# A change to a kernel

A Trainium2 kernel in raw Bass. Each change is traced through the code before it is run; then its result is given, and at the end why.

## The inputs

The reference program's inputs, by name, type and shape:

~~~text
L0_attn_x: float32 [1, 1024, 256]
L0_attn_w_qkv: float32 [256, 768]
L0_attn_w_out: float32 [256, 256]
L0_attn_decay_param: float32 [16]
L0_ffn_router_w: float32 [8, 256]
L0_ffn_w_gate_up: float32 [8, 256, 1024]
L0_ffn_w_down: float32 [8, 512, 256]
L0_ffn_shared_gate_up: float32 [256, 1024]
L0_ffn_shared_down: float32 [512, 256]
~~~

## The kernel

This version passes the check below. Parts that the changes do not touch are left out, as marked.

~~~python
from contextlib import ExitStack
import concourse.bass as bass
from concourse import mybir
ALU = mybir.AluOpType
ACT = mybir.ActivationFunctionType
AX = mybir.AxisListType
F32 = mybir.dt.float32
F32R = mybir.dt.float32r
BF16 = mybir.dt.bfloat16
I32 = mybir.dt.int32
P = 128
HEADS = 16
EPS_LN = 1e-5
EPS_DEN = 1e-6
SLOTS = 144
HS = SLOTS // 2
WARM = 14
def build(nc, x, w_qkv, w_out, decay_param, router_w, w_gate_up, w_down, shared_gate_up, shared_down, out):
    _, T, D = x.shape
    E, _, F2 = w_gate_up.shape
    F = F2 // 2
    NT = T // P
    KC = D // P
    FC = F // P
    NH = T // 512
    TH = NT // NH
    HC = HEADS // KC
    HD = D // HEADS
    TILES = (T + E * (SLOTS - 1)) // SLOTS
    STEPS = (T - 1) // SLOTS
    ROWS = (TILES + 2) * SLOTS
    x_rows = x.rearrange("a (i p) d -> p (a i) d", p=P)
    out_rows = out.rearrange("a (i p) d -> p (a i) d", p=P)
    sorted_rows = nc.dram_tensor("sorted_rows", (ROWS, D), F32, kind="Internal").ap()
    rden_rows = nc.dram_tensor("rden_rows", (NT * D, P), F32, kind="Internal").ap()
    with ExitStack() as ctx:
        def sb(name, shape, dt):
            return ctx.enter_context(nc.sbuf_tensor(name, shape, dt))
        def sem(name):
            return ctx.enter_context(nc.semaphore(name))
        ident = sb("ident", [P, P], F32)
        before = sb("before", [P, P], BF16)
        ones = sb("ones", [P, P], BF16)
        eps = sb("eps", [P, 1], F32)
        root_eps = sb("root_eps", [P, 1], F32)
        head_of = sb("head_of", [P, HC], F32)
        spread = sb("spread", [HEADS, KC, P], F32)
        em = sb("em", [P, E], F32)
        em_int = sb("em_int", [P, E], I32)
        steps_int = sb("steps_int", [P, E, STEPS], I32)
        steps = sb("steps", [P, E, STEPS], F32)
        restart = sb("restart", [P, E, NT], F32)
        ones8 = sb("ones8", [P, E], F32)
        ZK = 16
        ZW = ROWS * D // P // ZK
        zeros = sb("zeros", [P, ZW], F32)
        x_sb = sb("x_sb", [P, NT, D], F32)
        xn = sb("xn", [P, NT, D], F32)
        bn = sb("bn", [P, NT, 6], F32)
        mv = sb("mv", [P, NT, 2], F32)
        ve = sb("ve", [P, NT], F32)
        sd = sb("sd", [P, NT], F32)
        rs = sb("rs", [P, NT], F32)
        rt = sb("rt", [P, NT], F32)
        rstd = sb("rstd", [P, NT], F32)
        shift = sb("shift", [P, NT], F32)
        xT_hi = sb("xT_hi", [P, KC, T], F32R)
        xT_lo = sb("xT_lo", [P, KC, T], F32R)
        router = sb("router", [E, D], F32)
        rT = sb("rT", [P, KC, 2, E], F32R)
        low_logits = sb("low_logits", [P, E, NT], F32)
        logits = sb("logits", [P, E, NT], F32)
        top = sb("top", [P, NT], F32)
        is_top = sb("is_top", [P, E, NT], F32)
        cand = sb("cand", [P, E, NT], F32)
        first = sb("first", [P, NT], F32)
        chosen = sb("chosen", [P, E, NT], BF16)
        upto = sb("upto", [P, E, NT], F32)
        pos = sb("pos", [P, E, NT], F32)
        over = sb("over", [P, E, STEPS], F32)
        tiles_of = sb("tiles_of", [P, E], F32)
        tiles_one = sb("tiles_one", [P, E], F32)
        tiles_upto = sb("tiles_upto", [P, E], F32)
        base = sb("base", [P, E], F32)
        slot = sb("slot", [P, NT], F32)
        slot_row = sb("slot_row", [P, NT], I32)
        plan = sb("plan", [1, E], I32)
        gexp = sb("gexp", [P, NT], F32)
        gone = sb("gone", [P, NT], F32)
        gate = sb("gate", [P, NT], F32)
        wqkv = sb("wqkv", [P, KC, 3 * D], F32)
        wqkv_hi = sb("wqkv_hi", [P, KC, 3 * D], F32R)
# ... lines 93 to 102 left out
        kv_sb = sb("kv_sb", [P, 512], F32)
        q_sb = sb("q_sb", [P, KC, T], F32)
        ksum = sb("ksum", [P, KC, T], F32)
        kvsum = sb("kvsum", [P, KC, T], F32)
        den = sb("den", [P, NT * HEADS], F32)
        rden = sb("rden", [P, NT * HEADS], F32)
# ... lines 109 to 114 left out
        sdn = sb("sdn", [P, FC, D], F32)
        hT_hi = [sb(f"hT_hi{n}", [P, FC, 512], F32R) for n in range(NH)]
        hT_lo = [sb(f"hT_lo{n}", [P, FC, 512], F32R) for n in range(NH)]
        gu = [sb(f"gu{p}", [P, KC, F2], F32) for p in range(2)]
        dn = [sb(f"dn{p}", [P, FC, D], F32) for p in range(2)]
        yT = sb("yT", [P, KC, SLOTS], F32)
        yrow = sb("yrow", [HS, 2, D], F32)
        early = wqkv[:, :, :].rearrange("p c n -> p (c n)")
        xg = early[0:HS, 0:2 * D].rearrange("p (j d) -> p j d", j=2)
        xgT = k_sb[:, 0:KC * SLOTS].rearrange("p (c s) -> p c s", c=KC)
        hr = early[:, 2 * D:2 * D + FC * SLOTS].rearrange("p (f s) -> p f s", f=FC)
        lrow = early[0:2 * E, 0:T].rearrange("p (n t) -> p n t", n=NH)
        second_hi = wqkv_hi[:, :, :].rearrange("p c n -> p (c n)")
        second_lo = wqkv_lo[:, :, :].rearrange("p c n -> p (c n)")
        sdn_hi = second_hi[:, 0:FC * D].rearrange("p (f d) -> p f d", f=FC)
        sdn_lo = second_lo[:, 0:FC * D].rearrange("p (f d) -> p f d", f=FC)
        wout_hi = second_hi[:, FC * D:(FC + KC) * D].rearrange("p (c d) -> p c d", c=KC)
        wout_lo = second_lo[:, FC * D:(FC + KC) * D].rearrange("p (c d) -> p c d", c=KC)
        h_sb = sgu[:, 0, :].rearrange("p (b t) -> p b t", b=2)
        act_sb = rz
        silu_sb = [early[:, 2 * D:].rearrange("p (b t) -> p b t", b=2), rz]
        rspread = ksum
        y_tok = q_sb[:, :, :].rearrange("p c (j d) -> p (c j) d", d=D)
        ps = ctx.enter_context(nc.psum_tensor("ps", [P, 8, 512], F32))
        ROUTE = 6
        logit_ps = ps[:, 7, 0:NT * 2 * E].rearrange("p (i h e) -> p h e i", h=2, e=E)
        rank_ps = ps[:, ROUTE, 128:128 + NT * E]
        count_ps = ps[:, ROUTE, 192:192 + NT * E]
        s_x = [sem(f"s_x{n}") for n in range(2 * NH)]
        s_router = sem("s_router")
        s_dec = sem("s_dec")
        s_wqkv = sem("s_wqkv")
        s_wout = sem("s_wout")
        s_sgu = sem("s_sgu")
        s_sdn = sem("s_sdn")
        s_gu = [sem(f"s_gu{p}") for p in range(2)]
        s_dn = [sem(f"s_dn{p}") for p in range(2)]
        s_zero = sem("s_zero")
        s_const = sem("s_const")
        s_var = sem("s_var")
        s_sd = sem("s_sd")
# ... lines 156 to 167 left out
        s_top = sem("s_top")
        s_gexp = sem("s_gexp")
        s_chosen = sem("s_chosen")
        s_rank = sem("s_rank")
# ... lines 172 to 177 left out
        s_wlo = sem("s_wlo")
        s_dece = sem("s_dece")
        s_dech = sem("s_dech")
        s_decp = sem("s_decp")
        s_qkv = sem("s_qkv")
        s_er = sem("s_er")
        s_kv = sem("s_kv")
        s_q = sem("s_q")
        s_qmin = sem("s_qmin")
        s_qk = sem("s_qk")
        s_den = sem("s_den")
        s_rden = sem("s_rden")
        s_rdT = sem("s_rdT")
        s_rdTc = sem("s_rdTc")
        s_rdram = sem("s_rdram")
        s_spread = sem("s_spread")
        s_att = sem("s_att")
        s_atth = sem("s_atth")
        s_attl = sem("s_attl")
# ... lines 197 to 218 left out
        s_gather = sem("s_gather")
# ... lines 220 to 222 left out
        s_out = sem("s_out")
        s_dve = sem("s_dve")
        block = ctx.enter_context(nc.Block())
        gu_dram = w_gate_up.rearrange("e (c p) n -> e p c n", p=P)
        dn_dram = w_down.rearrange("e (c p) n -> e p c n", p=P)
        gate_bank = [4, 0, 2, 4] + [2, 0, 4, 2]
        def three(o, w_hi, w_lo, m_hi, m_lo, start, stop):
            nc.tensor.matmul(o, w_hi, m_hi, start=start, stop=False)
            nc.tensor.matmul(o, w_hi, m_lo, start=False, stop=False)
            return nc.tensor.matmul(o, w_lo, m_hi, start=False, stop=stop)
        @block.sync
        def _(sp):
            for n in range(2 * NH):
                two = slice(2 * n, 2 * n + 2)
                sp.dma_start(x_sb[:, two, :], x_rows[:, two, :]).then_inc(s_x[n], 16)
            sp.dma_start(router[:, :], router_w).then_inc(s_router, 16)
            sp.dma_start(dec_in[:, :], decay_param.rearrange("(h o) -> h o", o=1)).then_inc(s_dec, 16)
            sp.dma_start(wqkv[:, :, :], w_qkv.rearrange("(c p) n -> p c n", p=P)).then_inc(s_wqkv, 16)
            sp.wait_ge(s_wqkv, 16)
            sp.dma_start(sgu[:, :, :], shared_gate_up.rearrange("(c p) n -> p c n", p=P)).then_inc(s_sgu, 16)
            sp.wait_ge(s_const, 1)
            sp.dma_start(sorted_rows.rearrange("r d -> (r d)").rearrange("(p k w) -> p k w", p=P, k=ZK),
                         zeros[:, :].unsqueeze(1).broadcast_to([P, ZK, ZW])).then_inc(s_zero, 16)
            sp.dma_start(sdn[:, :, :], shared_down.rearrange("(c p) n -> p c n", p=P)).then_inc(s_sdn, 16)
            sp.dma_start(wout[:, :, :], w_out.rearrange("(c p) n -> p c n", p=P)).then_inc(s_wout, 16)
            for e in range(2):
                sp.dma_start(gu[e][:, :, :], gu_dram[e]).then_inc(s_gu[e], 16)
                sp.dma_start(dn[e][:, :, :], dn_dram[e]).then_inc(s_dn[e], 16)
            def refill(i, p):
                done = sp.value_load(plan[0:1, bass.ds(2 * i + p, 1)], min_val=1, max_val=TILES)
                sp.wait_ge(s_gup, 2 * done)
                sp.dma_start(gu[p][:, :, :], gu_dram[bass.ds(2 * i + (p + 2), 1)].rearrange("e p c n -> p (e c) n")).then_inc(s_gu[p], 16)
                sp.wait_ge(s_down, done)
                sp.dma_start(dn[p][:, :, :], dn_dram[bass.ds(2 * i + (p + 2), 1)].rearrange("e p c n -> p (e c) n")).then_inc(s_dn[p], 16)
            sp.wait_ge(s_scatter, 16 * NT)
            sp.wait_ge(s_wlo, 3)
            sp.dma_start(xg, sorted_rows[SLOTS:2 * SLOTS, :].rearrange("(j p) d -> p j d", p=HS)).then_inc(s_xg0, 16)
            sp.wait_ge(s_rdTc, 1)
            sp.dma_start(rden_rows.rearrange("(q d) t -> q d t", d=HD), rdT[:, :].unsqueeze(1).broadcast_to([NT * HEADS, HD, P])).then_inc(s_rdram, 16)
            sp.wait_ge(s_plan, 1)
            with sp.Fori(0, E // 2 - 1) as i:
                for p in range(2):
                    refill(i, p)
            sp.wait_ge(s_rdram, 16)
            for c in range(KC):
                sp.dma_start(rspread[:, c, :].rearrange("p (i t) -> p i t", i=NT),
                             rden_rows.rearrange("(i c p) t -> c p i t", c=KC, p=P)[c]).then_inc(s_spread, 16)
            for i in range(NT):
                sp.wait_ge(s_fin, i + 1)
                sp.dma_start(out_rows[:, i, :], x_sb[:, i, :]).then_inc(s_out, 16)
            sp.wait_ge(s_out, 16 * NT)
        @block.gpsimd
        def _(pool):
            pool.memset(eps[:, :], EPS_LN)
            pool.memset(zeros[:, :], 0.0).then_inc(s_const, 1)
            pool.memset(ident[:, :], 0.0).then_inc(s_const, 1)
            pool.memset(ones[:, :], 1.0).then_inc(s_const, 1)
            pool.memset(head_of[:, :], 1.0).then_inc(s_const, 1)
            pool.memset(spread[:, :, :], 1.0).then_inc(s_const, 1)
            pool.wait_ge(s_const, 5)
            pool.affine_select(out=ident[:, :], in_=ident[:, :], compare_op=ALU.not_equal, fill=1.0,
                               base=0, pattern=[[-1, P]], channel_multiplier=1).then_inc(s_const, 1)
            pool.affine_select(out=before[:, :], in_=ones[:, :], compare_op=ALU.is_gt, fill=0.0,
                               base=0, pattern=[[1, P]], channel_multiplier=-1).then_inc(s_const, 1)
            pool.affine_select(out=head_of[:, :], in_=head_of[:, :], compare_op=ALU.is_ge, fill=0.0,
                               base=0, pattern=[[-HD, HC]], channel_multiplier=1).then_inc(s_const, 1)
            pool.affine_select(out=spread[:, :, :], in_=spread[:, :, :], compare_op=ALU.is_ge, fill=0.0,
                               base=0, pattern=[[P, KC], [1, P]], channel_multiplier=-HD).then_inc(s_const, 1)
            pool.wait_ge(s_const, 9)
            pool.affine_select(out=head_of[:, :], in_=head_of[:, :], compare_op=ALU.is_ge, fill=0.0,
                               base=HD - 1, pattern=[[HD, HC]], channel_multiplier=-1).then_inc(s_const, 1)
            pool.affine_select(out=spread[:, :, :], in_=spread[:, :, :], compare_op=ALU.is_ge, fill=0.0,
                               base=HD - 1, pattern=[[-P, KC], [-1, P]], channel_multiplier=HD).then_inc(s_const, 1)
            pool.iota(em_int[:, :], pattern=[[1, E]], base=-E, channel_multiplier=0).then_inc(s_const, 1)
            pool.iota(steps_int[:, :, :], pattern=[[0, E], [SLOTS, STEPS]], base=SLOTS,
                      channel_multiplier=0).then_inc(s_const, 1)
            pool.memset(restart[:, :, :], 1.0).then_inc(s_const, 1)
            pool.memset(ones8[:, :], 1.0).then_inc(s_const, 1)
            pool.memset(yT[:, :, :], 0.0).then_inc(s_yT, 1)
            pool.memset(yrow[:, :, :], 0.0).then_inc(s_yrow, 1)
            pool.wait_ge(s_const, 15)
            pool.memset(restart[:, :, 0:1], 0.0).then_inc(s_const, 1)
            pool.tensor_copy(em[:, :], em_int[:, :]).then_inc(s_const, 1)
            pool.tensor_copy(steps[:, :, :], steps_int[:, :, :]).then_inc(s_const, 1)
            for k, j in enumerate((1, 2, 0)):
                if k == 0:
                    pool.wait_ge(s_whk, 1)
                else:
                    pool.wait_ge(s_whi, k)
                cols = slice(j * D, (j + 1) * D)
                pool.tensor_tensor(wqkv_lo[:, :, cols], wqkv[:, :, cols], wqkv_hi[:, :, cols].bitcast(F32), ALU.subtract).then_inc(s_wlo, 1)
            for k in range(4):
                pool.wait_ge(s_shi, k + 1)
                c, cols = k // 2, slice((k % 2) * F, (k % 2 + 1) * F)
                pool.tensor_tensor(sgu_lo[:, c, cols], sgu[:, c, cols], sgu_hi[:, c, cols].bitcast(F32), ALU.subtract).then_inc(s_slo, 1)
            pool.wait_ge(s_zero, 16)
            pool.wait_ge(s_yrow, 1)
            pool.dma_start(sorted_rows[0:SLOTS, :].rearrange("(j p) d -> p j d", p=HS), yrow[:, :, :]).then_inc(s_ystore, 16)
            n, c = 0, 1
            pool.wait_ge(s_er, 4)
            pool.tensor_scalar(ez[:, 1, :], ez[:, 1, :], 1.0, None, ALU.min).then_inc(s_qmin, 1)
            pool.wait_ge(s_qmin, 1)
            pool.tensor_tensor(q_sb[:, c, n * 512:(n + 1) * 512], ez[:, 1, :], rz[:, 1, :], ALU.add).then_inc(s_q, 1)
            pool.wait_ge(s_slot, 1)
            for i in range(NT):
                pool.wait_ge(s_xs, i + 1)
                pool.indirect_dma_start(sorted_rows, bass.IndirectOffsetOnAxis(ap=slot_row[:, i:i + 1], axis=0),
                                        xn[:, i, :], None).then_inc(s_scatter, 16)
            pool.wait_ge(s_phi, 2)
            pool.tensor_tensor(wout_lo, wout[:, :, :], wout_hi.bitcast(F32), ALU.subtract).then_inc(s_plo, 1)
            pool.wait_ge(s_plan, 1)
            total = pool.value_load(plan[0:1, E - 1:E], min_val=E, max_val=TILES)
            with pool.Fori(0, total) as t:
                pool.wait_ge(s_xgT, t + 1)
                pool.dma_start(xg, sorted_rows[bass.ds(t * SLOTS + 2 * SLOTS, SLOTS), :].rearrange("(j p) d -> p j d", p=HS)).then_inc(s_xg, 16)
                pool.wait_ge(s_yrow, t + 2)
                pool.dma_start(sorted_rows[bass.ds(t * SLOTS, SLOTS), :].rearrange("(j p) d -> p j d", p=HS), yrow[:, :, :]).then_inc(s_ystore, 16)
            pool.wait_ge(s_yrow, total + 2)
            pool.dma_start(sorted_rows[bass.ds(total * SLOTS, SLOTS), :].rearrange("(j p) d -> p j d", p=HS), yrow[:, :, :]).then_inc(s_ystore, 16)
            pool.wait_ge(s_ystore, 16 * total + 32)
            pool.sem_inc(s_stored, 1)
            pool.wait_ge(s_stored, 1)
            for i in range(NT):
                pool.indirect_dma_start(y_tok[:, i, :], None, sorted_rows,
                                        bass.IndirectOffsetOnAxis(ap=slot_row[:, i:i + 1], axis=0)).then_inc(s_gather, 16)
            pool.wait_ge(s_gather, 16 * NT)
            pool.wait_ge(s_xg, 16 * total)
        @block.scalar
        def _(act):
            A = nc.scalar.activation
            def norm(n):
                act.wait_ge(s_rstd, n + 1)
                for i in (n * TH + 2, n * TH + 3):
                    A(xn[:, i, :], x_sb[:, i, :], ACT.Identity, scale=rstd[:, i:i + 1], bias=shift[:, i:i + 1]).then_inc(s_xna, 1)
            def x_hi(n):
                act.wait_ge(s_xT, TH * (n + 1))
                for c in range(KC):
                    A(xT_hi[:, c, n * 512:(n + 1) * 512], ps[:, 4 + c, :], ACT.Copy).then_inc(s_xhi, 1)
            act.wait_ge(s_const, 1)
            A(root_eps[:, :], eps[:, :], ACT.Sqrt)
            act.wait_ge(s_var, 1)
# ... lines 364 to 376 left out
            def scale_tokens(tiles):
                act.wait_ge(s_xT, NT)
                act.wait_ge(s_slot, 1)
                for i in tiles:
                    A(xn[:, i, :], xn[:, i, :], ACT.Identity, scale=gate[:, i:i + 1]).then_inc(s_xs, 1)
            for a in range(2 * NH):
                if a == 2:
                    act.wait_ge(s_top, 1)
                    A(gexp[:, :], top[:, :], ACT.Exp, scale=-1.0).then_inc(s_gexp, 1)
                for j, t in ((0, 3 * a), (1, 3 * a + 2)):
                    act.wait_ge(s_qkv, t + 1)
                    if a >= 1:
                        act.wait_ge((s_kv, s_q)[j], a)
                    A(ez[:, j, :], ps[:, t % 4, :], ACT.Exp)
                    A(rz[:, j, :], ps[:, t % 4, :], ACT.Relu).then_inc(s_er, 1)
                    if t == 0:
                        x_hi(1)
                    if t == 3:
                        act.wait_ge(s_wlo, 3)
                        act.wait_ge(s_lrow, NH)
                        A(lrow[:, 1, :], ps[0:2 * E, ROUTE, :], ACT.Copy).then_inc(s_lcopy, 1)
                    if t in (6, 8, 9):
# ... lines 399 to 404 left out
            def sorted_copy(done, bank):
                act.wait_ge(s_xgT, done)
                A(xgT, ps[:, bank, 0:KC * SLOTS].rearrange("p (c s) -> p c s", c=KC), ACT.Copy).then_inc(s_xgc, 1)
            def shared_silu(n):
                for f in range(FC + 1):
# ... lines 410 to 420 left out
                    if n == 1 and f < KC:
                        act.wait_ge(s_att, f + 1)
                        A(att_hi[:, f, :], kvsum[:, f, :], ACT.Copy).then_inc(s_atth, 1)
                    if n == 0 and f == FC:
                        sorted_copy(1, 7)
# ... lines 426 to 431 left out
            shared_silu(0)
            act.wait_ge(s_q, 2 * NH)
            act.wait_ge(s_plan, 1)
            total = act.value_load(plan[0:1, E - 1:E], min_val=E, max_val=TILES)
            with act.Fori(0, total) as t:
                for h in range(2):
                    act.wait_ge(s_gup, 2 * t + (h + 1))
                    A(act_sb[:, h, 0:2 * SLOTS], ps[:, 2 * h, 0:2 * SLOTS], ACT.Silu).then_inc(s_silu, 1)
                sorted_copy(t + 2, 4)
                act.wait_ge(s_down, t + 1)
                A(yT[:, :, :], ps[:, 5:7, 0:SLOTS], ACT.Copy).then_inc(s_yT, 1)
            shared_silu(1)
        @block.vector
        def _(dve):
            steps_done = [0]
            def link(ins):
                steps_done[0] += 1
                ins.then_inc(s_dve, 1)
                dve.wait_ge(s_dve, steps_done[0])
            V = nc.vector
            def statistics(i):
                if i % 2 == 0:
                    dve.wait_ge(s_x[i // 2], 16)
                return V.bn_stats(bn[:, i, :], x_sb[:, i, :])
            def variances(n):
                for i in range(n * TH, (n + 1) * TH):
                    ins = V.bn_aggr(mv[:, i, :], bn[:, i, :])
                ins.then_inc(s_var, 1)
                dve.wait_ge(s_var, n + 1)
                h = slice(n * TH, (n + 1) * TH)
                V.tensor_scalar(ve[:, h], mv[:, h, 1], EPS_LN, None, ALU.add)
            def normalise(n):
                h = slice(n * TH, (n + 1) * TH)
                dve.wait_ge(s_sd, n + 1)
                link(V.reciprocal(rs[:, h], sd[:, h]))
                link(V.scalar_tensor_tensor(rt[:, h], rs[:, h], -0.5, rs[:, h], ALU.mult, ALU.mult))
                link(V.tensor_tensor(rt[:, h], rt[:, h], ve[:, h], ALU.mult))
                link(V.scalar_tensor_tensor(rstd[:, h], rt[:, h], 1.5, rs[:, h], ALU.add, ALU.mult))
                V.scalar_tensor_tensor(shift[:, h], mv[:, h, 0], -1.0, rstd[:, h], ALU.mult, ALU.mult).then_inc(s_rstd, 1)
                for i in (n * TH, n * TH + 1):
                    V.tensor_scalar(xn[:, i, :], x_sb[:, i, :], mv[:, i, 0:1], rstd[:, i:i + 1], ALU.subtract, ALU.mult).then_inc(s_xn, 1)
            def x_lo(n):
                cols = slice(n * 512, (n + 1) * 512)
                for c in range(KC):
                    dve.wait_ge(s_xhi, 2 * n + c + 1)
                    V.tensor_tensor(xT_lo[:, c, cols], ps[:, 4 + c, :], xT_hi[:, c, cols].bitcast(F32), ALU.subtract).then_inc(s_xlo, 1)
            em_b = em[:, :].unsqueeze(2).broadcast_to([P, E, NT])
            flat = "p e i -> p (e i)"
            def choose():
                dve.wait_ge(s_logit, 1)
                link(V.tensor_copy(low_logits[:, :, :], logit_ps[:, 1, :, :]))
                link(V.tensor_tensor(logits[:, :, :], low_logits[:, :, :], logit_ps[:, 0, :, :], ALU.add))
                V.tensor_reduce(top[:, :], logits[:, :, :].rearrange("p e i -> p i e"), AX.X, ALU.max).then_inc(s_top, 1)
                dve.wait_ge(s_top, 1)
                link(V.tensor_tensor(is_top[:, :, :], logits[:, :, :], top[:, :].unsqueeze(1).broadcast_to([P, E, NT]), ALU.is_equal))
                dve.wait_ge(s_const, 18)
                link(V.tensor_tensor(cand[:, :, :], is_top[:, :, :], em_b, ALU.mult))
                link(V.tensor_reduce(first[:, :], cand[:, :, :].rearrange("p e i -> p i e"), AX.X, ALU.min))
                V.tensor_tensor(chosen[:, :, :], em_b, first[:, :].unsqueeze(1).broadcast_to([P, E, NT]), ALU.is_equal).then_inc(s_chosen, 1)
            def place():
                dve.wait_ge(s_rank, 1)
                link(V.tensor_tensor_scan(upto[:, :, :].rearrange(flat), restart[:, :, :].rearrange(flat), count_ps, 0.0, ALU.mult, ALU.add))
                link(V.tensor_tensor(pos[:, :, :].rearrange(flat), upto[:, :, :].rearrange(flat), count_ps, ALU.subtract))
                link(V.tensor_tensor(pos[:, :, :].rearrange(flat), pos[:, :, :].rearrange(flat), rank_ps, ALU.add))
                link(V.tensor_tensor(over[:, :, :], upto[:, :, NT - 1:NT].broadcast_to([P, E, STEPS]), steps[:, :, :], ALU.is_gt))
                link(V.tensor_reduce(tiles_of[:, :], over[:, :, :], AX.X, ALU.add))
                link(V.tensor_scalar(tiles_one[:, :], tiles_of[:, :], 1.0, None, ALU.add))
                link(V.tensor_tensor_scan(tiles_upto[:, :], ones8[:, :], tiles_one[:, :], 0.0, ALU.mult, ALU.add))
                link(V.tensor_tensor(base[:, :], tiles_upto[:, :], tiles_one[:, :], ALU.subtract))
                link(V.scalar_tensor_tensor(pos[:, :, :], base[:, :].unsqueeze(2).broadcast_to([P, E, NT]), float(SLOTS), pos[:, :, :], ALU.mult, ALU.add))
                link(V.tensor_tensor(pos[:, :, :], pos[:, :, :], chosen[:, :, :], ALU.mult))
                link(V.tensor_reduce(slot[:, :], pos[:, :, :].rearrange("p e i -> p i e"), AX.X, ALU.add))
                dve.wait_ge(s_gexp, 1)
                link(V.tensor_scalar(gone[:, :], gexp[:, :], 1.0, None, ALU.add))
                V.reciprocal(gate[:, :], gone[:, :])
                V.tensor_scalar(slot_row[:, :], slot[:, :], float(SLOTS), None, ALU.add).then_inc(s_slot, 1)
                V.tensor_copy(plan[:, :], tiles_upto[0:1, :]).then_inc(s_plan, 1)
            for i in range(TH):
                ins = statistics(i)
            link(ins)
            variances(0)
            normalise(0)
            dve.wait_ge(s_wqkv, 16)
            V.tensor_copy(wqkv_hi[:, :, D:2 * D], wqkv[:, :, D:2 * D]).then_inc(s_whk, 1)
            dve.wait_ge(s_rhi, 1)
            V.tensor_tensor(rT[:, :, 1, :], ps[:, 7, 0:KC * E].rearrange("p (c e) -> p c e", e=E),
                            rT[:, :, 0, :].bitcast(F32), ALU.subtract).then_inc(s_rlo, 1)
            statistics(TH)
            statistics(TH + 1)
            x_lo(0)
            statistics(TH + 2)
            link(statistics(TH + 3))
            variances(1)
            normalise(1)
# ... lines 526 to 528 left out
            dve.wait_ge(s_dece, 1)
            link(V.tensor_scalar(dec_1[:, :], dec_e[:, :], 1.0, None, ALU.add))
            V.reciprocal(dec_h[:, :], dec_1[:, :]).then_inc(s_dech, 1)
            for a in range(2 * NH):
                n, c = a // 2, a % 2
                cols = slice(n * 512, (n + 1) * 512)
                rate = decay[:, c:c + 1].broadcast_to([P, 512])
                dve.wait_ge(s_er, 2 * a + 1)
                link(V.scalar_tensor_tensor(k_sb[:, :], ez[:, 0, :], 1.0, rz[:, 0, :], ALU.min, ALU.add))
                dve.wait_ge(s_qkv, 3 * a + 2)
                V.tensor_tensor(kv_sb[:, :], k_sb[:, :], ps[:, (3 * a + 1) % 4, :], ALU.mult).then_inc(s_kv, 1)
                if a == 0:
                    x_lo(1)
                    dve.wait_ge(s_decp, 1)
                    link(V.tensor_copy(decay[:, :], ps[:, 7, 64:64 + KC]))
                if a == 1:
                    choose()
                V.tensor_tensor_scan(ksum[:, c, cols], rate, k_sb[:, :], ksum[:, c, n * 512 - 1:n * 512] if n else 0.0, ALU.mult, ALU.add)
                if a == 1:
                    place()
                dve.wait_ge(s_kv, a + 1)
                link(V.tensor_tensor_scan(kvsum[:, c, cols], rate, kv_sb[:, :], kvsum[:, c, n * 512 - 1:n * 512] if n else 0.0, ALU.mult, ALU.add))
                if a != 1:
                    dve.wait_ge(s_er, 2 * a + 2)
                    V.scalar_tensor_tensor(q_sb[:, c, cols], ez[:, 1, :], 1.0, rz[:, 1, :], ALU.min, ALU.add).then_inc(s_q, 1)
            def times_q(sums, c, n):
                cols = slice(n * 512, (n + 1) * 512)
                return V.tensor_tensor(sums[:, c, cols], q_sb[:, c, cols], sums[:, c, cols], ALU.mult)
            def shared_hidden(n, f):
                k = n * FC + f
                if f < FC:
                    dve.wait_ge(s_ss, k + 1)
                    dve.wait_ge(s_sg, 2 * k + 2)
                    if k >= 2:
                        dve.wait_ge(s_shl, k - 1)
                    V.tensor_tensor(h_sb[:, k % 2, :], silu_sb[n][:, k % 2, :], ps[:, gate_bank[k] + 1, :], ALU.mult).then_inc(s_sh, 1)
                if f >= 1:
                    dve.wait_ge(s_shh, k)
                    V.tensor_tensor(hT_lo[n][:, f - 1, :], h_sb[:, (k - 1) % 2, :], hT_hi[n][:, f - 1, :].bitcast(F32), ALU.subtract).then_inc(s_shl, 1)
            dve.wait_ge(s_slo, 4)
            dve.wait_ge(s_q, 2 * NH)
            for c in range(KC):
                times_q(ksum, c, 0).then_inc(s_qk, 1)
            shared_hidden(0, 0)
            for c in range(KC):
                times_q(ksum, c, 1).then_inc(s_qk, 1)
            for f in range(1, FC):
                shared_hidden(0, f)
                if f == KC:
                    dve.wait_ge(s_den, 1)
                    link(V.tensor_scalar(den[:, :], ps[:, ROUTE, 0:NT * HEADS], EPS_DEN, None, ALU.max))
                    V.reciprocal(rden[:, :], den[:, :]).then_inc(s_rden, 1)
                if f <= KC:
                    for n in range(NH):
                        ins = times_q(kvsum, f - 1, n)
                    link(ins)
            shared_hidden(0, FC)
            dve.wait_ge(s_phi, 2)
            V.tensor_tensor(sdn_lo, sdn[:, :, :], sdn_hi.bitcast(F32), ALU.subtract).then_inc(s_plo, 1)
            def rows_copy(t):
                dve.wait_ge(s_yback, t + 1)
                dve.wait_ge(s_ystore, 16 * t + 16)
                V.tensor_copy(yrow[:, :, :].rearrange("p j d -> p (j d)"), ps[0:HS, 7, :]).then_inc(s_yrow, 1)
            dve.wait_ge(s_plan, 1)
            total = dve.value_load(plan[0:1, E - 1:E], min_val=E, max_val=TILES)
            with dve.Fori(0, total) as t:
                for h in range(2):
                    dve.wait_ge(s_silu, 2 * t + (h + 1))
                    V.tensor_tensor(hr[:, 2 * h:2 * h + 2, :].rearrange("p f s -> p (f s)"), act_sb[:, h, 0:2 * SLOTS],
                                    ps[:, 2 * h + 1, 0:2 * SLOTS], ALU.mult).then_inc(s_hr, 1)
                    if h == 0:
                        rows_copy(t)
            rows_copy(total)
            dve.wait_ge(s_spread, 16 * KC)
            for c in range(KC):
                V.tensor_tensor(kvsum[:, c, :], kvsum[:, c, :], rspread[:, c, :], ALU.mult).then_inc(s_att, 1)
            for f in range(FC + 1):
                shared_hidden(1, f)
                if f < KC:
                    dve.wait_ge(s_atth, f + 1)
                    V.tensor_tensor(att_lo[:, f, :], kvsum[:, f, :], att_hi[:, f, :].bitcast(F32), ALU.subtract).then_inc(s_attl, 1)
            for i in range(TH):
                dve.wait_ge(s_acc, i + 1)
                V.tensor_tensor(x_sb[:, i, :], x_sb[:, i, :], ps[:, 4 + i, 0:D], ALU.add).then_inc(s_sum, 1)
            dve.wait_ge(s_gather, 16 * NT)
            for i in range(NT):
                if i < TH:
                    dve.wait_ge(s_sum, i + 1)
                V.tensor_tensor(x_sb[:, i, :], x_sb[:, i, :], y_tok[:, i, :], ALU.add).then_inc(s_fin if i < TH else s_sum, 1)
            for i in range(TH, NT):
                dve.wait_ge(s_acc, i + 1)
                dve.wait_ge(s_sum, i + 1)
                V.tensor_tensor(x_sb[:, i, :], x_sb[:, i, :], ps[:, 4 + i % TH, 0:D], ALU.add).then_inc(s_fin, 1)
        @block.tensor
        def _(pe):
            mm = nc.tensor.matmul
            tr = nc.tensor.transpose
            def transpose_tokens(n):
                for j in range(TH):
                    i = n * TH + j
                    if j < 2:
                        pe.wait_ge(s_xn, 2 * n + j + 1)
                    else:
                        pe.wait_ge(s_xna, 2 * n + j - 1)
                    if n and j == 0:
                        pe.wait_ge(s_xlo, 2)
                    for c in range(KC):
                        ins = tr(ps[:, 4 + c, j * P:(j + 1) * P], xn[:, i, c * P:(c + 1) * P], ident[:, :])
                    ins.then_inc(s_xT, 1)
            def router_logits(n):
                pe.wait_ge(s_rlo, 1)
                pe.wait_ge(s_xlo, 2 * n + 2)
                if n:
                    pe.wait_ge(s_lcopy, 1)
                cols = slice(n * 512, (n + 1) * 512)
                both = ps[0:2 * E, ROUTE, :]
                mm(both, rT[:, 0, :, :].rearrange("p h e -> p (h e)"), xT_hi[:, 0, cols], start=True, stop=False)
                for c in range(KC):
                    mm(both[0:E, :], rT[:, c, 0, :], xT_lo[:, c, cols], start=False, stop=False, skip_group_check=True)
                mm(both, rT[:, 1, :, :].rearrange("p h e -> p (h e)"), xT_hi[:, 1, cols], start=False, stop=True).then_inc(s_lrow, 1)
            def transpose_logits():
                pe.wait_ge(s_q, 1)
                pe.wait_ge(s_lcopy, NH)
                for i in range(NT):
                    n, j = i // TH, i % TH
                    ins = tr(ps[:, 7, i * 2 * E:(i + 1) * 2 * E], lrow[:, n, j * P:(j + 1) * P], ident[0:2 * E, 0:2 * E])
                ins.then_inc(s_logit, 1)
            def ranks():
                pe.wait_ge(s_chosen, 1)
                pick = chosen[:, :, :].rearrange("p e i -> p (e i)")
                mm(rank_ps, before[:, :], pick, start=True, stop=True)
                mm(count_ps, ones[:, :], pick, start=True, stop=True).then_inc(s_rank, 1)
            def qkv_tile(t):
                a, j = t // 3, (1, 2, 0)[t % 3]
# ... lines 663 to 678 left out
                def hi_hi():
                    for kc in range(KC):
                        if t == 0:
                            pe.wait_ge(s_xhi, kc + 1)
                        mm(o, wqkv_hi[:, kc, cols], xT_hi[:, kc, rows], start=(kc == 0), stop=False)
                def hi_lo(last):
                    for kc in range(KC):
                        if t == 0:
                            pe.wait_ge(s_xlo, kc + 1)
                        ins = mm(o, wqkv_hi[:, kc, cols], xT_lo[:, kc, rows], start=False, stop=last and kc == KC - 1)
                    return ins
                def lo_hi(last):
                    if t < 3:
                        pe.wait_ge(s_wlo, t + 1)
                    for kc in range(KC):
                        ins = mm(o, wqkv_lo[:, kc, cols], xT_hi[:, kc, rows], start=False, stop=last and kc == KC - 1)
                    return ins
# ... lines 696 to 702 left out
                ins.then_inc(s_qkv, 1)
            def shared_tile(n, f, u, total=None):
                k = n * FC + f
                if k == 0:
                    pe.wait_ge(s_slo, 3 + u)
                if k == 1 and u == 0:
                    pe.wait_ge(s_er, 4 * NH - 1)
                if k == 2 and u == 0:
                    pe.wait_ge(s_er, 4 * NH)
                    pe.wait_ge(s_kv, 2 * NH)
                if f == 3:
                    pe.wait_ge((s_ss, s_sh)[u], k - 2)
# ... lines 715 to 722 left out
            def denominators(tiles):
                pe.wait_ge(s_qk, KC * (max(tiles) // TH + 1))
                for i in tiles:
                    for c in range(KC):
                        col = i * HEADS + c * HC
                        ins = mm(ps[:, ROUTE, col:col + HC], ksum[:, c, i * P:(i + 1) * P], head_of[:, :], start=True, stop=True)
                return ins
            def transpose_sorted(bank, s_load, loaded):
                pe.wait_ge(s_load, loaded)
                for c in range(KC):
                    for j in range(2):
                        col = c * SLOTS + j * HS
                        ins = tr(ps[:, bank, col:col + HS], xg[:, j, c * P:(c + 1) * P], ident[0:HS, 0:HS])
                ins.then_inc(s_xgT, 1)
            def transpose_back(copied):
                pe.wait_ge(s_yT, copied)
                for c in range(KC):
                    for j in range(2):
                        ins = tr(ps[0:HS, 7, j * D + c * P:j * D + (c + 1) * P], yT[:, c, j * HS:(j + 1) * HS], ident[:, :])
                ins.then_inc(s_yback, 1)
            pe.wait_ge(s_const, 3)
            with pe.Fori(0, WARM) as _i:
                mm(ps[:, 0, :], ones[:, :], ones[:, :].unsqueeze(1).broadcast_to([P, 4, P]), start=True, stop=True)
            pe.wait_ge(s_const, 11)
            pe.wait_ge(s_router, 16)
            for c in range(KC):
# ... lines 749 to 771 left out
            def read_end():
                e = len(ends)
                ends.append(pe.value_load(plan[0:1, e:e + 1], min_val=e + 1, max_val=TILES))
# ... lines 775 to 848 left out
_INS = ['L0_attn_x', 'L0_attn_w_qkv', 'L0_attn_w_out', 'L0_attn_decay_param', 'L0_ffn_router_w', 'L0_ffn_w_gate_up',
        'L0_ffn_w_down', 'L0_ffn_shared_gate_up', 'L0_ffn_shared_down']
_OUTS = [((1, 1024, 256), 'float32')]
def kernel(**inputs):
# ... lines 853 to 858 left out
    for name in _INS:
        a = _np.ascontiguousarray(inputs[name])
        arrays[f"in_{name}_dram"] = a
        args.append(nc.dram_tensor(f"in_{name}_dram", a.shape, _mybir.dt.from_np(a.dtype), kind="ExternalInput").ap())
    for i, (shape, dtype) in enumerate(_OUTS):
        dt = _mybir.dt.from_np(_np.dtype(dtype))
        args.append(nc.dram_tensor(f"out_{i}_dram", shape, dt, kind="ExternalOutput").ap())
# ... lines 866 to 869 left out
~~~

## The check

Each version is built for the chip and then run in the instruction-level simulator with its race detector on. The run must end, and the outputs must be finite and agree with the reference within bounds. A version can fail by a data race, a semaphore race, a deadlock, NaN or inf, wrong values, a read of memory that it has not written, or a refusal by the build. The simulator fills memory that was never written with NaN and refuses most reads of bytes that still belong to an earlier tile.

## Change 1, to the kernel above

~~~diff
--- before.py
+++ after.py
@@ -41,14 +41,15 @@
         ident = sb("ident", [P, P], F32)
         before = sb("before", [P, P], BF16)
         ones = sb("ones", [P, P], BF16)
+        nothing = sb("nothing", [P, P], BF16)
         eps = sb("eps", [P, 1], F32)
         root_eps = sb("root_eps", [P, 1], F32)
         head_of = sb("head_of", [P, HC], F32)
         spread = sb("spread", [HEADS, KC, P], F32)
         em = sb("em", [P, E], F32)
         em_int = sb("em_int", [P, E], I32)
-        steps_int = sb("steps_int", [P, E, STEPS], I32)
-        steps = sb("steps", [P, E, STEPS], F32)
+        steps_int = sb("steps_int", [P, E, STEPS + 1], I32)
+        steps = sb("steps", [P, E, STEPS + 1], F32)
         restart = sb("restart", [P, E, NT], F32)
         ones8 = sb("ones8", [P, E], F32)
         ZK = 16
@@ -68,7 +69,6 @@
         xT_lo = sb("xT_lo", [P, KC, T], F32R)
         router = sb("router", [E, D], F32)
         rT = sb("rT", [P, KC, 2, E], F32R)
-        low_logits = sb("low_logits", [P, E, NT], F32)
         logits = sb("logits", [P, E, NT], F32)
         top = sb("top", [P, NT], F32)
         is_top = sb("is_top", [P, E, NT], F32)
@@ -77,9 +77,8 @@
         chosen = sb("chosen", [P, E, NT], BF16)
         upto = sb("upto", [P, E, NT], F32)
         pos = sb("pos", [P, E, NT], F32)
-        over = sb("over", [P, E, STEPS], F32)
+        over = sb("over", [P, E, STEPS + 1], F32)
         tiles_of = sb("tiles_of", [P, E], F32)
-        tiles_one = sb("tiles_one", [P, E], F32)
         tiles_upto = sb("tiles_upto", [P, E], F32)
         base = sb("base", [P, E], F32)
         slot = sb("slot", [P, NT], F32)
@@ -137,7 +136,7 @@
         y_tok = q_sb[:, :, :].rearrange("p c (j d) -> p (c j) d", d=D)
         ps = ctx.enter_context(nc.psum_tensor("ps", [P, 8, 512], F32))
         ROUTE = 6
-        logit_ps = ps[:, 7, 0:NT * 2 * E].rearrange("p (i h e) -> p h e i", h=2, e=E)
+        logit_ps = ps[:, 7, 0:NT * 2 * E].rearrange("p (i h e) -> p e i h", h=2, e=E)
         rank_ps = ps[:, ROUTE, 128:128 + NT * E]
         count_ps = ps[:, ROUTE, 192:192 + NT * E]
         s_x = [sem(f"s_x{n}") for n in range(2 * NH)]
@@ -184,6 +183,7 @@
         s_kv = sem("s_kv")
         s_q = sem("s_q")
         s_qmin = sem("s_qmin")
+        s_qkv_sum = sem("s_qkv_sum")
         s_qk = sem("s_qk")
         s_den = sem("s_den")
         s_rden = sem("s_rden")
@@ -277,12 +277,13 @@
             pool.memset(zeros[:, :], 0.0).then_inc(s_const, 1)
             pool.memset(ident[:, :], 0.0).then_inc(s_const, 1)
             pool.memset(ones[:, :], 1.0).then_inc(s_const, 1)
+            pool.memset(nothing[:, :], 0.0)
             pool.memset(head_of[:, :], 1.0).then_inc(s_const, 1)
             pool.memset(spread[:, :, :], 1.0).then_inc(s_const, 1)
             pool.wait_ge(s_const, 5)
             pool.affine_select(out=ident[:, :], in_=ident[:, :], compare_op=ALU.not_equal, fill=1.0,
                                base=0, pattern=[[-1, P]], channel_multiplier=1).then_inc(s_const, 1)
-            pool.affine_select(out=before[:, :], in_=ones[:, :], compare_op=ALU.is_gt, fill=0.0,
+            pool.affine_select(out=before[:, :], in_=nothing[:, :], compare_op=ALU.is_gt, fill=-1.0,
                                base=0, pattern=[[1, P]], channel_multiplier=-1).then_inc(s_const, 1)
             pool.affine_select(out=head_of[:, :], in_=head_of[:, :], compare_op=ALU.is_ge, fill=0.0,
                                base=0, pattern=[[-HD, HC]], channel_multiplier=1).then_inc(s_const, 1)
@@ -294,7 +295,7 @@
             pool.affine_select(out=spread[:, :, :], in_=spread[:, :, :], compare_op=ALU.is_ge, fill=0.0,
                                base=HD - 1, pattern=[[-P, KC], [-1, P]], channel_multiplier=HD).then_inc(s_const, 1)
             pool.iota(em_int[:, :], pattern=[[1, E]], base=-E, channel_multiplier=0).then_inc(s_const, 1)
-            pool.iota(steps_int[:, :, :], pattern=[[0, E], [SLOTS, STEPS]], base=SLOTS,
+            pool.iota(steps_int[:, :, :], pattern=[[0, E], [SLOTS, STEPS + 1]], base=0,
                       channel_multiplier=0).then_inc(s_const, 1)
             pool.memset(restart[:, :, :], 1.0).then_inc(s_const, 1)
             pool.memset(ones8[:, :], 1.0).then_inc(s_const, 1)
@@ -303,7 +304,8 @@
             pool.wait_ge(s_const, 15)
             pool.memset(restart[:, :, 0:1], 0.0).then_inc(s_const, 1)
             pool.tensor_copy(em[:, :], em_int[:, :]).then_inc(s_const, 1)
-            pool.tensor_copy(steps[:, :, :], steps_int[:, :, :]).then_inc(s_const, 1)
+            pool.tensor_copy(steps[:, :, 1:], steps_int[:, :, 1:]).then_inc(s_const, 1)
+            pool.memset(steps[:, :, 0:1], -1.0).then_inc(s_const, 1)
             for k, j in enumerate((1, 2, 0)):
                 if k == 0:
                     pool.wait_ge(s_whk, 1)
@@ -328,6 +330,9 @@
                 pool.wait_ge(s_xs, i + 1)
                 pool.indirect_dma_start(sorted_rows, bass.IndirectOffsetOnAxis(ap=slot_row[:, i:i + 1], axis=0),
                                         xn[:, i, :], None).then_inc(s_scatter, 16)
+            pool.wait_ge(s_q, 2 * NH)
+            for c in range(KC):
+                pool.tensor_tensor(kvsum[:, c, :], q_sb[:, c, :], kvsum[:, c, :], ALU.mult).then_inc(s_qkv_sum, 1)
             pool.wait_ge(s_phi, 2)
             pool.tensor_tensor(wout_lo, wout[:, :, :], wout_hi.bitcast(F32), ALU.subtract).then_inc(s_plo, 1)
             pool.wait_ge(s_plan, 1)
@@ -444,10 +449,14 @@
         @block.vector
         def _(dve):
             steps_done = [0]
-            def link(ins):
+            def mark(ins):
                 steps_done[0] += 1
                 ins.then_inc(s_dve, 1)
-                dve.wait_ge(s_dve, steps_done[0])
+                return steps_done[0]
+            def need(step):
+                dve.wait_ge(s_dve, step)
+            def link(ins):
+                need(mark(ins))
             V = nc.vector
             def statistics(i):
                 if i % 2 == 0:
@@ -479,31 +488,33 @@
             flat = "p e i -> p (e i)"
             def choose():
                 dve.wait_ge(s_logit, 1)
-                link(V.tensor_copy(low_logits[:, :, :], logit_ps[:, 1, :, :]))
-                link(V.tensor_tensor(logits[:, :, :], low_logits[:, :, :], logit_ps[:, 0, :, :], ALU.add))
+                link(V.tensor_reduce(logits[:, :, :], logit_ps, AX.X, ALU.add))
                 V.tensor_reduce(top[:, :], logits[:, :, :].rearrange("p e i -> p i e"), AX.X, ALU.max).then_inc(s_top, 1)
                 dve.wait_ge(s_top, 1)
                 link(V.tensor_tensor(is_top[:, :, :], logits[:, :, :], top[:, :].unsqueeze(1).broadcast_to([P, E, NT]), ALU.is_equal))
-                dve.wait_ge(s_const, 18)
+                dve.wait_ge(s_const, 19)
                 link(V.tensor_tensor(cand[:, :, :], is_top[:, :, :], em_b, ALU.mult))
                 link(V.tensor_reduce(first[:, :], cand[:, :, :].rearrange("p e i -> p i e"), AX.X, ALU.min))
                 V.tensor_tensor(chosen[:, :, :], em_b, first[:, :].unsqueeze(1).broadcast_to([P, E, NT]), ALU.is_equal).then_inc(s_chosen, 1)
             def place():
                 dve.wait_ge(s_rank, 1)
-                link(V.tensor_tensor_scan(upto[:, :, :].rearrange(flat), restart[:, :, :].rearrange(flat), count_ps, 0.0, ALU.mult, ALU.add))
-                link(V.tensor_tensor(pos[:, :, :].rearrange(flat), upto[:, :, :].rearrange(flat), count_ps, ALU.subtract))
-                link(V.tensor_tensor(pos[:, :, :].rearrange(flat), pos[:, :, :].rearrange(flat), rank_ps, ALU.add))
-                link(V.tensor_tensor(over[:, :, :], upto[:, :, NT - 1:NT].broadcast_to([P, E, STEPS]), steps[:, :, :], ALU.is_gt))
-                link(V.tensor_reduce(tiles_of[:, :], over[:, :, :], AX.X, ALU.add))
-                link(V.tensor_scalar(tiles_one[:, :], tiles_of[:, :], 1.0, None, ALU.add))
-                link(V.tensor_tensor_scan(tiles_upto[:, :], ones8[:, :], tiles_one[:, :], 0.0, ALU.mult, ALU.add))
-                link(V.tensor_tensor(base[:, :], tiles_upto[:, :], tiles_one[:, :], ALU.subtract))
+                up = mark(V.tensor_tensor_scan(upto[:, :, :].rearrange(flat), restart[:, :, :].rearrange(flat), count_ps, 0.0, ALU.mult, ALU.add))
+                dve.wait_ge(s_gexp, 1)
+                one = mark(V.tensor_scalar(gone[:, :], gexp[:, :], 1.0, None, ALU.add))
+                need(up)
+                more = mark(V.tensor_tensor(over[:, :, :], upto[:, :, NT - 1:NT].broadcast_to([P, E, STEPS + 1]), steps[:, :, :], ALU.is_gt))
+                at = mark(V.tensor_tensor(pos[:, :, :].rearrange(flat), upto[:, :, :].rearrange(flat), rank_ps, ALU.add))
+                need(more)
+                own = mark(V.tensor_reduce(tiles_of[:, :], over[:, :, :], AX.X, ALU.add))
+                need(one)
+                V.reciprocal(gate[:, :], gone[:, :])
+                need(own)
+                link(V.tensor_tensor_scan(tiles_upto[:, :], ones8[:, :], tiles_of[:, :], 0.0, ALU.mult, ALU.add))
+                link(V.tensor_tensor(base[:, :], tiles_upto[:, :], tiles_of[:, :], ALU.subtract))
+                need(at)
                 link(V.scalar_tensor_tensor(pos[:, :, :], base[:, :].unsqueeze(2).broadcast_to([P, E, NT]), float(SLOTS), pos[:, :, :], ALU.mult, ALU.add))
                 link(V.tensor_tensor(pos[:, :, :], pos[:, :, :], chosen[:, :, :], ALU.mult))
                 link(V.tensor_reduce(slot[:, :], pos[:, :, :].rearrange("p e i -> p i e"), AX.X, ALU.add))
-                dve.wait_ge(s_gexp, 1)
-                link(V.tensor_scalar(gone[:, :], gexp[:, :], 1.0, None, ALU.add))
-                V.reciprocal(gate[:, :], gone[:, :])
                 V.tensor_scalar(slot_row[:, :], slot[:, :], float(SLOTS), None, ALU.add).then_inc(s_slot, 1)
                 V.tensor_copy(plan[:, :], tiles_upto[0:1, :]).then_inc(s_plan, 1)
             for i in range(TH):
@@ -551,9 +562,9 @@
                 if a != 1:
                     dve.wait_ge(s_er, 2 * a + 2)
                     V.scalar_tensor_tensor(q_sb[:, c, cols], ez[:, 1, :], 1.0, rz[:, 1, :], ALU.min, ALU.add).then_inc(s_q, 1)
-            def times_q(sums, c, n):
+            def q_ksum(c, n):
                 cols = slice(n * 512, (n + 1) * 512)
-                return V.tensor_tensor(sums[:, c, cols], q_sb[:, c, cols], sums[:, c, cols], ALU.mult)
+                V.tensor_tensor(ksum[:, c, cols], q_sb[:, c, cols], ksum[:, c, cols], ALU.mult).then_inc(s_qk, 1)
             def shared_hidden(n, f):
                 k = n * FC + f
                 if f < FC:
@@ -568,20 +579,16 @@
             dve.wait_ge(s_slo, 4)
             dve.wait_ge(s_q, 2 * NH)
             for c in range(KC):
-                times_q(ksum, c, 0).then_inc(s_qk, 1)
+                q_ksum(c, 0)
             shared_hidden(0, 0)
             for c in range(KC):
-                times_q(ksum, c, 1).then_inc(s_qk, 1)
+                q_ksum(c, 1)
             for f in range(1, FC):
                 shared_hidden(0, f)
                 if f == KC:
                     dve.wait_ge(s_den, 1)
                     link(V.tensor_scalar(den[:, :], ps[:, ROUTE, 0:NT * HEADS], EPS_DEN, None, ALU.max))
                     V.reciprocal(rden[:, :], den[:, :]).then_inc(s_rden, 1)
-                if f <= KC:
-                    for n in range(NH):
-                        ins = times_q(kvsum, f - 1, n)
-                    link(ins)
             shared_hidden(0, FC)
             dve.wait_ge(s_phi, 2)
             V.tensor_tensor(sdn_lo, sdn[:, :, :], sdn_hi.bitcast(F32), ALU.subtract).then_inc(s_plo, 1)
@@ -600,6 +607,7 @@
                         rows_copy(t)
             rows_copy(total)
             dve.wait_ge(s_spread, 16 * KC)
+            dve.wait_ge(s_qkv_sum, KC)
             for c in range(KC):
                 V.tensor_tensor(kvsum[:, c, :], kvsum[:, c, :], rspread[:, c, :], ALU.mult).then_inc(s_att, 1)
             for f in range(FC + 1):
~~~

### Trace

1. The hunks, in order.
 - New `nothing` [P,P] BF16; `steps_int`, `steps`, `over` grow to STEPS + 1; `low_logits` and `tiles_one` go.
 - `logit_ps` is viewed as "p e i h" (bank 7).
 - New semaphore `s_qkv_sum`.
 - Pool: an unmarked memset of `nothing`; `before` is built from it with fill -1.0; the iota starts at 0; `steps` is filled by a copy of 1: and a memset of column 0, one more `s_const` increment.
 - Pool: after the scatters, two multiplies `kvsum *= q_sb`, each raising `s_qkv_sum`.
 - DVE: `link` is split into `mark` and `need`.
 - DVE: `choose` uses one reduce and waits for 19; `place` is reordered.
 - DVE: `times_q` becomes `q_ksum`; the kvsum multiplies and their link leave the f loop; a wait for `s_qkv_sum` ≥ KC comes before the `rspread` multiply.

2. Space and shapes. STEPS = 1023 // 144 = 7, so the step arrays have 8 columns. With E = 8, three arrays gain 32 bytes each and `nothing` takes 256; `low_logits` gives back 256 and `tiles_one` 32. Net growth is 64 bytes per partition. The whole total cannot be formed because declarations are left out.

3. The `nothing` memset carries no increment. Can `affine_select` read it early? It stands before the memsets of `head_of` and `spread`, and Pool then does `pool.wait_ge(s_const, 5)`. The five increments are zeros, ident, ones, head_of, spread. The Trainium skill states that each Q7 is strict FIFO and that an instruction completes only when all eight cores are done. Completion of `spread` therefore implies every core finished its share of `nothing`. The wait closes this.

4. Count of `s_const`: 5 memsets, 4 selects = 9, two selects and two iotas = 13, `restart` and `ones8` = 15, then restart column 0 = 16, em = 17, steps copy = 18, steps memset = 19. `dve.wait_ge(s_const, 19)` covers all. The PE waits at 3 and 11 see the same prefix as before: ones is the third increment, the second spread select the eleventh.

5. Is `before` right? The condition is j - p > 0. Where true the value is 0, else -1. With `before` as stationary operand, `rank_ps[j]` = minus the number of chosen p ≥ j. `upto` is the scan of counts, restarted at tile 0 of each expert, inclusive of the current tile. So `pos` = prior + count - #(p ≥ j) = prior + #(p < j), the old `upto - count + rank`. For j = 0 with count 10: prior + 10 - 10 = prior. For j = 127, chosen: prior + 10 - 1 = prior + 9. BF16 holds 0 and -1 exactly.

6. `steps`: the iota gives 0, 144, ..., 1008; column 0 is overwritten by -1 in `steps` and columns 1: come from the iota. Is every column written before it is read? The copy writes 1:, the memset 0:1, and 19 covers both. `upto > -1` is always 1, so `tiles_of` is 1 plus the number of multiples exceeded, which was `tiles_one`. An expert with 0 tokens gets 1; one with 145 gets 2. The scan and `base` use this correctly.

7. `choose`: the view of 128 columns, order (i h e), becomes [P, E, NT, 2] with strides 1, 16, 8. The reduce over X adds h = 0 and h = 1 into fp32 `logits` [P, E, NT], the same two summands. It has one PSUM input, on VectorE, three free dims. `s_logit` orders it after the transposes. `link` orders it before the max. Column 64:66 of bank 7, `decay`, was copied in a == 0, before the transposes.

8. `place`, with up = k. `need(up)` is k, one = k + 1, more = k + 2, at = k + 3, own = k + 4. Can another increment satisfy `need(up)`? All `s_dve` increments come from DVE, a strict FIFO engine, so k is reached by the scan itself. `more` and `at` read `upto` after need(up). The reduce reads `over` after need(more). `reciprocal` reads `gone` after need(one). The tile scan follows need(own); `base` follows its link. The `pos` update follows the link on `base` and need(at). `gate` is unmarked but precedes `slot_row`, whose increment ACT waits for; FIFO completion covers it.

9. The earlier `dve.wait_ge(s_gexp, 1)`: does ACT's gexp need something now behind it? ACT issues gexp at a == 2 after finishing a == 1. That needs `s_q` ≥ 1 (DVE a == 0), `s_kv` ≥ 1, `s_lrow` and `s_wlo`. None comes from `place`; `s_top` is raised in `choose`. No cycle. In printed lines, bank 6 is next overwritten by `denominators`, which waits for `s_qk`, raised after `place`.

10. The Pool multiplies. Operands are fp32 SBUF, legal for GpSimd. `pool.wait_ge(s_q, 2 * NH)` is 4: DVE at a = 0, 2, 3 and Pool at a = 1. All four are needed, so no subset can meet it. DVE's increment at a = 3 follows `link(...)` of the kvsum scan, so all four kvsum quarters are written. Pool's own q quarter raised `s_q` too, so the Q7 cores are ordered.

11. Can the wait hang? Pool has by then issued the scatters; `s_q` = 4 needs DVE a = 3, which needs `s_er`, `s_qkv` and nothing later from Pool. ACT's `scale_tokens` feeds the scatters, and its call site is left out, but Pool already had to pass them. DVE waits for `s_qkv_sum` ≥ 2 only after `rows_copy(total)`, and Pool raises it before its loop. No cycle appears.

12. Readers of kvsum: DVE multiplies it with `rspread` after `s_qkv_sum` ≥ KC; ACT's `att_hi` and DVE's `att_lo` come after `s_att` and `s_atth`. The removed `link(ins)` ordered only kvsum for DVE; `rden` has its own link and increment, and `shared_hidden` has its own waits.

13. `y_tok` is `q_sb`. The gathers write bytes that Pool's multiplies read. Formerly the last q readers were on DVE and `s_yrow` ordered them. Now Pool reads them, and Pool has no direct wait on `s_qkv_sum`. Between stand `wout_lo` with `s_plo`, the loop, then `pool.sem_inc(s_stored, 1)` and `pool.wait_ge(s_stored, 1)`. The loop's DMAs and the gathers are SWDGE: the Q7 cores write their descriptors, and each core is strict FIFO. A core that writes a gather's descriptors has finished its own multiply share, but other cores' shares are not covered by that alone. The skill warns that sequencer-only increments do not signal completion; whether `sem_inc` is one is not stated.

14. Is there another chain? PE's wait on `s_plo` sits in left-out lines. In time, at least eight trips with round trips through PE, ACT and DVE lie between, so the old bytes are read long before. The remaining doubt is how the detector orders Pool's own earlier work against its gather; no printed line shows the two unordered across engines.

15. Forecast: the arithmetic, counts and waits hold, with no certain fault. The riskiest access is Pool's read of `q_sb` against the gather into `y_tok`, held by Pool's FIFO and the `s_stored` pair. A data race there is the leading alternative. The expectation is a pass.

Verdict before the run: it passes the check (chance of passing: 72 in 100).

### Result

The version failed with a data race.

~~~text
RaceCondition: Single-core race (core 0)
WRITE(q_sb) without proper synchronization with prior op READ(q_sb) which is Pool instruction #47, but this WRITE is only synchronized with Pool instructions through #38. The current op is SDMA packets on SWDGE queue 0 (qPoolDynamic) engines 0,1,2,3,4,5,6,7,8,9,10,11,12,13,14,15 (#26 on engine 0).
Prior Instruction I-251 :  PL TensorTensor wait:S[s_q]>=4 out=[dt.float32@kvsum_set:[[2048, 128], [1, 1024]]] in=[dt.float32@q_sb_set:[[2048, 128], [1, 1024]], dt.float32@kvsum_set:[[2048, 128], [1, 1024]]] op=AluOpType.mult  update:S[s_qkv_sum]++1
Current Instruction I-311 :  PL DMACopy out=[dt.float32@q_sb_set:[[2048, 128], [1, 256]]] in=[dt.float32@sorted_rows_set:[[256, 2448], [1, 256]], dt.int32@slot_row_set:[[8, 128], [1, 1]], R[Pool_last_index_309]] queue=qPoolDynamic mode=Copy oob_is_err=True cce_op=AluOpType.bypass single_packet=False ant_dge_precooked=False  update:S[s_gather]+=16
~~~

## Trying a fix

Step 13 found the pair: I-251, Pool instruction #47, reads `q_sb` and raises `s_qkv_sum`, while gather I-311 writes it as `y_tok`, covered only through #38. Pool must wait for both increments before the gathers; that point keeps the multiplies overlapping the loop.

~~~diff
--- before.py
+++ after.py
@@ -348,4 +348,5 @@
             pool.sem_inc(s_stored, 1)
             pool.wait_ge(s_stored, 1)
+            pool.wait_ge(s_qkv_sum, KC)
             for i in range(NT):
                 pool.indirect_dma_start(y_tok[:, i, :], None, sorted_rows,
~~~

Both multiplies raise `s_qkv_sum` on completion, so a count of `KC` = 2 puts both reads before every gather. Both are issued earlier on Pool, so the wait cannot close a cycle, and the count never passes 2. No space is added. The earlier DVE reads of `q_sb` precede the `s_yrow` increments that Pool awaits. The remaining risk is a fault hidden behind this one in the last projection or the final sums. Chance of passing: 90 in 100.

The patched version passed the check.

The run confirms that waiting for both `s_qkv_sum` increments before the gathers removes the race and hides no second fault; the patched version was not run on a chip. The patch cures the fault and gives up no part of the change, since the wait stands after the loop. The same wait directly after the two multiplies would also order them, but would hold back the work that Pool issues next.

## Why change 1 failed

A DMA that overwrites bytes read by an engine needs that read's completion before it is issued, even when the same engine issues the DMA. By the Trainium skill's PSUM page, sem ops run on the sequencer and do not signal completion of engine work, so the `s_stored` pair supplies no such order.

In the passing kernel DVE did these multiplies through `times_q`, closed by `link(ins)` before the `s_yrow` increments on which Pool waits.

The GPSIMD page says a later Pool instruction is not held until all cores finish an earlier one. The loop of at least E trips probably spends far longer than the multiplies need; harm on a chip is unclear (not run).

The trace in hindsight. Steps 13 and 14 found the place and closed it wrongly. Step 13 wrote of `sem_inc` that "whether `sem_inc` is one is not stated", but the PSUM page names sem ops among sequencer-only instructions, whose increments may fire while engine work is in flight.

Step 14 put elapsed time in place of an order: "so the old bytes are read long before". It also looked for a pair "unordered across engines", although a Pool instruction and a DMA that Pool issues are themselves such a pair. Listing every printed wait on `s_qkv_sum` would have shown that only DVE waits, and after its last `s_yrow` increment. Step 14 left the unprinted use of `s_plo` as an open chain; the message shows that it did not bring the multiplies' completion back to Pool.

Step 12 weighed the removed `link(ins)` for kvsum alone. Once the multiplies left DVE, their reads of `q_sb` no longer stood before DVE's `s_yrow` increments. Step 15 then took Pool's FIFO and `s_stored` as the protection, and its named alternative was the actual result. The patched version adds the direct wait that step 13 had found missing.

To carry over. When a read moves to the engine that later issues a DMA overwriting the same bytes, follow the read's completion, directly or through other engines' waits, to a wait or an explicit drain before that DMA; queue order, a bare `sem_inc` and a long delay do not replace it.
